# A change to a kernel

A Trainium2 kernel in raw Bass. Each change is traced through the code before it is run; then its result is given, and at the end why.

## The inputs

The reference program's inputs, by name, type and shape:

~~~text
L0_attn_x: float32 [4, 1024, 128]
L0_attn_slope_rate: float32 [8, 1, 1]
L0_attn_qkvu_w: float32 [512, 128]
L0_attn_qkvu_b: float32 [512]
L0_attn_out_w: float32 [128, 128]
L0_attn_out_b: float32 [128]
L0_attn_theta: float32 [8, 1, 16]
L0_ffn_wqkv: float32 [2, 128, 1536]
L0_ffn_q_scale: float32 [2, 64]
L0_ffn_k_scale: float32 [2, 64]
L0_ffn_wo: float32 [2, 512, 128]
L0_ffn_ln_g: float32 [2, 128]
L0_ffn_ln_b: float32 [2, 128]
L0_ffn_w1: float32 [2, 128, 682]
L0_ffn_b1: float32 [2, 682]
L0_ffn_w2: float32 [2, 341, 128]
L0_ffn_b2: float32 [2, 128]
L1_attn_wave_w: float32 [16, 128]
L1_attn_wave_b: float32 [16]
L1_attn_kernel_w: float32 [512, 128]
L1_attn_kernel_b: float32 [512]
L1_attn_out_w: float32 [128, 128]
L1_ffn_gate_w: float32 [128, 8]
L1_ffn_gate_b: float32 [8]
L1_ffn_w1: float32 [8, 128, 128]
L1_ffn_b1: float32 [8, 128]
L1_ffn_w2: float32 [8, 128, 128]
L1_ffn_b2: float32 [8, 128]
L1_ffn_w3: float32 [8, 128, 128]
L1_ffn_b3: float32 [8, 128]
~~~

## The kernel

This version passes the check below. Parts that the changes do not touch are left out, as marked.

~~~python
import math
from contextlib import ExitStack
import concourse.bass as bass
from concourse import mybir
F32 = mybir.dt.float32
BF16 = mybir.dt.bfloat16
I32 = mybir.dt.int32
U32 = mybir.dt.uint32
ALU = mybir.AluOpType
ACT = mybir.ActivationFunctionType
AXX = mybir.AxisListType.X
P = 128
B, N, D = 4, 1024, 128
T = N // P
BLK = 512
J = N // BLK
TB = BLK // P
LN_EPS = 1e-5
H, HD = 8, 16
G = 2
RMS_EPS = 1e-6
TWO_PI_HI, TWO_PI_MID, TWO_PI_LO = 6.28125, 0.0019350051879882812, 3.0199159819e-07
PI_IN = 3.1415925
ROUND = 12582912.0
LAYERS, HB, DH, WIN = 2, 8, 64, 64
INNER = HB * DH
PAIRS = HB // 2
HID = int(D * 4 * 2 / 3)
FB = -(-HID // P)
FW = [min(P, HID - P * i) for i in range(FB)]
HALF = P // 2
MASKED = -1e30
S, KS = 33, 64
CW = 2 * H + H * S
SC = 3
NCH = S // SC
CHUNKS = T * NCH
BCH = TB * NCH
GB = 7
LAG = 2
HALF_TABLE = 2 * NCH - 1
E_ = 8
EARLY = B - 1
def ap3(tensor_ap, dims):
    return bass.AP(tensor=tensor_ap.tensor, offset=tensor_ap.offset, ap=[tensor_ap.ap[0]] + [list(d) for d in dims])
def plan(steps):
    where, nxt, turns = {}, {}, {}
    for part_, b, what, *a in steps:
        for key, pool in KEYS[part_][what](*a):
            i = nxt.get(pool, 0)
            bank = pool[i % len(pool)]
            nxt[pool] = i + 1
            where[(b, *key)] = (bank, turns.get(bank, 0))
            turns[bank] = turns.get(bank, 0) + 1
    return where, turns
PROJ, SCORE, TURN, CB = ("pa", "c1", "pb"), ("sc",), ("ta", "tb"), ("c0", "c1")
FIRST_AT = (0.0, 27.61, 55.22, 82.83)
SECOND_AT = (0.0, 27.61, 55.22, 82.75)
TAIL_AT = 23.47
KIND = (0, 1, 1, 2)
TILE_AT = (
# ... lines 62 to 65 left out
OPENING_AT = (
# ... lines 67 to 70 left out
DENSE_AT = (
# ... lines 72 to 75 left out
HEAD_AT = (
# ... lines 77 to 80 left out
CHUNK = (0, 8, 9, 30, 45, 60, 75, 88)
CHUNK_AT = (
    (19.58, 21.76, 23.03, 28.75, 33.26, 37.55, 41.3, 45.64),
    (19.61, 21.7, 23.03, 28.75, 33.26, 37.54, 41.32, 45.64),
    (19.61, 21.73, 22.85, 28.57, 32.94, 37.47, 41.22, 45.56),
)
X_AHEAD = (0, 4)
FOLD_AT = -1.85
SUM_LAG = 0.43
AT = {
    "pe": {"dense": 0.01, "proj": -2.08, "P": 1.06, "O": 1.24, "turn": -0.54, "v": -0.28, "oT": 1.72, "opening": -0.14, "S": -0.14, "wo": 1.91},
    "act": {"dense": 0.12, "P": 1.12, "rn": -1.72, "X": 0.41, "turn": -0.44, "v": -0.17, "oT": 1.81, "opening": -0.06, "proj": -2.05},
    "dve": {"proj": -1.98, "O": 1.2, "rn": -1.73, "rot": -1.34, "wo": 1.8, "opening": -0.1, "R": 0.75, "S": -0.02, "dense": -0.03},
}
NORMS = (0, 1, 2, 3, 4, 6, 5, 7)
def norm_steps(m):
    return [("mean", m), ("var", m)]
def feed_forward_steps(l, j):
    return norm_steps(2 + 2 * l + j) + [("ff", l, j, f) for f in range(FB)] + [("down", l, j)]
def opening_steps():
    steps = [("zero",), ("xT",)] + [("kq", i) for i in range(2 * J * G)] + [("vu",), ("kt",), ("u",), ("KV",), ("E", 0), ("E", 1), ("heads", 0), ("E", 2), ("heads", 1)]
    steps += [("square", 0), ("E", 3), ("heads", 2), ("rms", 0), ("heads", 3), ("y", 0), ("square", 1), ("ao", 0), ("rms", 1), ("mean", 0), ("y", 1), ("var", 0), ("ao", 1)]
    return steps + [("mean", 1), ("shift", 0, 0), ("var", 1), ("shift", 0, 1)]
def first_times(e, b):
    at = AT[e]
    out = [(time + at["opening"], step) for time, step in zip(OPENING_AT[KIND[b]], opening_steps())]
    if b == 0 and e in ("pe", "dve"):
        out.append((FOLD_AT, ("fold",)))
    for l in range(LAYERS):
        for what, phase in at.items():
            if what not in ("wo", "opening", "dense"):
                out += [(TILE_AT[KIND[b]][T * l + t] + phase, (what, l, t)) for t in range(T)]
        for j in range(J):
            if e != "act":
                out.append((TILE_AT[KIND[b]][T * l + TB * j + TB - 1] + at["wo"], ("wo", l, j)))
            steps = feed_forward_steps(l, j)
            if l == LAYERS - 1:
                steps += norm_steps(6 + j)
            out += [(time + at["dense"], step) for time, step in zip(DENSE_AT[KIND[b]][J * l + j], steps)]
            if l == 0:
                out.append((out[-1][0] + 0.1, ("shift", 1, j)))
    return out
def chunk_time(b, n):
    k = max(i for i in range(len(CHUNK) - 1) if n >= CHUNK[i])
    at = CHUNK_AT[KIND[b]]
    return at[k] + (at[k + 1] - at[k]) * (n - CHUNK[k]) / (CHUNK[k + 1] - CHUNK[k])
def second_times(b):
    lag = {"acc": SUM_LAG, "cT": SUM_LAG + 0.05, "co": SUM_LAG + 0.1}
    out = []
    for j in range(J):
        out += list(zip(HEAD_AT[KIND[b]][j], second_head(j)))
    out.append((HEAD_AT[KIND[b]][0][-1], ("w", 0)))
    for what, *a in second_steps()[HEAD:]:
        if what not in ("x2t", "wk", "pos"):
            out.append((chunk_time(b, when(what, *a)) + lag.get(what, 0), (what, *a)))
    return out
def schedule(e):
    out = []
    for b in range(B):
        out += [(FIRST_AT[b] + time, ("first", b, *step)) for time, step in first_times(e, b)]
        out += [(SECOND_AT[b] + time, ("second", b, *step)) for time, step in second_times(b) if b < B - 1 or time < TAIL_AT]
    return [step for _, step in sorted(out, key=lambda x: x[0])] + tail_steps()
def when(what, *a):
    if what == "w":
        return NCH * (a[0] - 1) + NCH // 2
    return BCH * (a[0] + 1) - 1 if what in ("cT", "co") else a[0]
def second_head(j):
    return [("x2t", j)] + [("wk", t) for t in range(TB * j, TB * (j + 1))] + [("pos", j)]
def second_steps():
    steps = second_head(0) + [("w", 0)]
    for n in range(CHUNKS + LAG):
        if n < CHUNKS:
            steps.append(("g", n))
            if n % NCH == NCH // 2 and n // NCH + 1 < T:
                steps.append(("w", n // NCH + 1))
        if n >= LAG:
            steps.append(("acc", n - LAG))
            if (n - LAG + 1) % BCH == 0:
                j = (n - LAG) // BCH
                steps += [("cT", j), ("co", j)]
        if n == HALF_TABLE - GB:
            steps += second_head(1)
    return steps
HEAD = 2 + TB + 1
OUT_A = (T, T, T, TB)
POS, POS_IDX = 11, 8
CLEAR = 14
GATING_0 = (1, 3, 12)
GATING_AT = (16, 18, 22, 24, 30, 36, 50)
QE = E_ * EARLY * J
QL = QE + E_
QA = QL + E_
def expert_part(q):
    if q < QE:
        m, k = divmod(q, E_ * J)
        return k // J, m, k % J
    return (q - QE) % E_, EARLY, (q - QE) // E_
def gating_steps(m):
    return [("x3T", m, j) for j in range(J)] + [("lg", m, j) for j in range(J)] + [("soft", m), ("rank", m), ("iT", m)]
def moe_steps(q0, q1, stages):
    out = []
    for q in range(q0, q1 + max(stages.values())):
        for what, lag in stages.items():
            if q0 <= q - lag < q1:
                out.append((what, q - lag))
    return out
def merge(main, side):
    out, done = [], 0
    for i, step in enumerate(main):
        out.append(step)
        while done < len(side) and (done + 1) * len(main) <= (i + 1) * len(side):
            out.append(side[done])
            done += 1
    return out + side[done:]
def tail_steps():
    late = second_head(1)
    done = {step for time, step in second_times(B - 1) if time < TAIL_AT}
    second = [("second", B - 1, *x) for x in late + [x for x in second_steps() if x not in late] if x not in done]
    products = {"h1": 0, "h2": 1, "y": 2}
    beside = gating_steps(0)[:4]
    for i, step in enumerate(moe_steps(0, QE, {**products, "vs": 5})):
        beside.append(step)
        m, k = divmod(i, 4 * E_ * J)
        if m == 0 and k in GATING_0:
            beside.append(gating_steps(0)[4 + GATING_0.index(k)])
        if m + 1 < EARLY and k in GATING_AT:
            beside.append(gating_steps(m + 1)[GATING_AT.index(k)])
    beside += [("x3T", EARLY, 0), ("lg", EARLY, 0)] + moe_steps(QE, QL, products)
    last = moe_steps(QL, QA, products)
    behind = [("x3T", EARLY, 1), ("lg", EARLY, 1)] + last[:3] + [("soft", EARLY), ("rank", EARLY)]
    for i, step in enumerate(last[3:]):
        behind.append(step)
        if i % 2 and i < 2 * TB:
            behind.append(("wa", i // 2))
        if step[0] == "y" and step[1] >= QL + 2:
            behind.append(("ws", step[1] - 2))
        if i == 2 * TB:
            behind.append(("iT", EARLY))
    behind += [("ws", QA - 2), ("ws", QA - 1)]
    h = len([x for x in late if x not in done])
    k = len(second) - CLEAR
    return [("moe", B, "load")] + second[:h] + merge(second[h:k], [("moe", B, *x) for x in beside]) + second[k:] + [("moe", B, *x) for x in behind]
FIRST_KEYS = {
    "xT": lambda: [(("xT", j), PROJ) for j in range(J)],
    "kq": lambda i: [(("kq", i), PROJ)],
    "zero": lambda: [], "fold": lambda: [(("fold",), PROJ)],
    "vu": lambda: [(("vu", j), PROJ) for j in range(J)],
    "u": lambda: [(("u", j), PROJ) for j in range(J)],
    "square": lambda j: [],
    "rms": lambda j: [(("rms", j), PROJ)],
    "kt": lambda: [(("kt", p), TURN) for p in range(T // 2)],
    "KV": lambda: [(("KV", j), TURN) for j in range(J)],
    "E": lambda p: [(("E", p, r), (("pa", "pb", "ta", "tb")[r],)) for r in range(4)],
    "heads": lambda p: [(("att",), SCORE)] if p == 0 else [],
    "y": lambda j: [],
    "ao": lambda j: [(("ao", j), PROJ)],
    "mean": lambda m: [(("mean", m), PROJ)],
    "var": lambda m: [(("var", m), PROJ)],
    "shift": lambda l, j: [], "rn": lambda l, t: [], "rot": lambda l, t: [], "X": lambda l, n: [],
    "proj": lambda l, t: [(("qp", l, t), PROJ), (("kp", l, t), PROJ)],
    "v": lambda l, t: [(("vp", l, t), PROJ)],
    "turn": lambda l, t: [(("qT", l, t), TURN), (("kT", l, t), TURN)],
    "S": lambda l, t: [(("S", l, t), SCORE)],
    "P": lambda l, t: [(("PT", l, t, i), TURN) for i in range(2)],
    "R": lambda l, t: [],
# ... lines 246 to 251 left out
SECOND_KEYS = {
# ... lines 253 to 258 left out
MOE_BANKS = ("pa", "pb", "ta", "tb")
FINAL = ("c0", "c1", "pa", "pb", "ta", "tb", "sc", "sc")
MOE_KEYS = {
# ... lines 262 to 267 left out
KEYS = {"first": FIRST_KEYS, "second": SECOND_KEYS, "moe": MOE_KEYS}
def build(nc, A):
    where, turns = plan(schedule("pe"))
    with ExitStack() as ctx:
        def sb(name, shape, dt=F32):
            return ctx.enter_context(nc.sbuf_tensor(name, shape, dt))
        psum = {n: ctx.enter_context(nc.psum_tensor(n, [P, BLK], F32)) for n in ("pa", "pb", "ta", "tb", "c0", "c1")}
        psum["sc"] = ctx.enter_context(nc.psum_tensor("sc", [P, 2, BLK], F32))
# ... lines 276 to 306 left out
        def col(i, rows=P):
            return cols[0:rows, i:i + 1]
# ... lines 309 to 320 left out
        SIZE_A, SIZE_C = 11264, 10144
# ... lines 322 to 324 left out
        def part(which, *shape):
            n = 1
            for s in shape:
                n *= s
            at = used[which]
            used[which] = at + n
            v = (pool_c if which == "c" else pool_a)[:, at:at + n]
            if len(shape) == 1:
                return v
            names = " ".join(f"d{i}" for i in range(len(shape)))
            return v.rearrange(f"p ({names}) -> p {names}", **{f"d{i}": s for i, s in enumerate(shape)})
# ... lines 336 to 342 left out
        KV = part("a", T, D)
# ... lines 344 to 352 left out
        PT = part("b", 2, PAIRS, 2, P)
# ... lines 354 to 382 left out
        prT, wt = (gates[:, k].rearrange("p m (t e) -> p m t e", t=T) for k in (2, 3))
        fin = pool_c[:, 0:B * N].rearrange("p (t d) -> p t d", d=D)
        few = pool_c[:, B * N:B * N + 12 * B * T].rearrange("p (k c) -> p k c", c=B * T)
        fbn = few[:, 0:6, :].rearrange("p k c -> p (k c)").rearrange("p (t c) -> p t c", c=6)
        fmv = few[:, 6:8, :].rearrange("p k c -> p (k c)").rearrange("p (t c) -> p t c", c=2)
        frs, fnb, ftmp = few[:, 8:10, :], few[:, 10, :], few[:, 11, :]
        x3T = pool_a[:, 5 * N:9 * N].rearrange("p (m n) -> p m n", m=B)
        h1s = pool_a[:, 9 * N:10 * N].rearrange("p (a b) -> p a b", a=2)
# ... lines 391 to 396 left out
        def ys(q):
            if QE <= q < QL:
                return ys8[:, q - QE, :]
            return csy[:, (q - QL) % 4, :] if q >= QL + 4 else ys4[:, (q - QL if q >= QL else q) % 4, :]
        def indT(m, at, n):
            return (vm[0:E_] if m == EARLY else wq[0:E_, N * m:N * (m + 1)])[:, at:at + n]
# ... lines 403 to 405 left out
        def lgS(m):
            return (x1, xb)[m % 2][0:E_, 1:1 + N]
# ... lines 408 to 418 left out
        tables = [nc.dram_tensor(f"rows_of_x2_{i}", (N + 1, 2 * D), F32, kind="Internal").ap() for i in range(2)]
        x3_dram = nc.dram_tensor("x3_of_all", (B * N, D), F32, kind="Internal").ap()
        PER = {
# ... lines 422 to 429 left out
        SEM = {n: ctx.enter_context(nc.semaphore(n)) for n in PER}
        MOE = {n: ctx.enter_context(nc.semaphore(f"d_{n}")) for n in ("x3", "max", "exp", "rank", "relu", "experts", "weighted", "sum")}
        filled = {n: ctx.enter_context(nc.semaphore(f"{n}_filled")) for n in psum}
        drained = {n: ctx.enter_context(nc.semaphore(f"{n}_drained")) for n in psum}
        loaded0 = ctx.enter_context(nc.semaphore("first_weights_loaded"))
        loaded1 = ctx.enter_context(nc.semaphore("opening_weights_loaded"))
        loaded = ctx.enter_context(nc.semaphore("weights_loaded"))
        setup = {n: ctx.enter_context(nc.semaphore(f"setup_{n}")) for n in ("dve", "act", "pool", "ready")}
        last = {n: ctx.enter_context(nc.semaphore(f"final_{n}")) for n in ("filled", "vacc", "turned", "v8", "bn", "rstd", "newton", "out_a", "out_v", "stored")}
        def reach(eng, sem, value):
            if not isinstance(value, int) or value > 0:
                eng.wait_ge(sem, value)
                if not isinstance(value, int) and eng in (nc.gpsimd, nc.sync):
                    apart(eng)
        def apart(eng):
            eng.nop(nofuse=True)
        def norm(name, m):
            return ("a_" if m < 2 else "") + "ln_" + name, NORMS.index(m) - (0 if m < 2 else 2)
        def wait_norm(eng, name, m, b):
            sem, n = norm(name, m)
            wait(eng, sem, b, n + 1)
        def wait(eng, name, b, n):
            reach(eng, SEM[name], b * PER[name] + n)
        def wait_filled(eng, key, b):
            if b < 0:
                return
            bank, n = where[(b, *key)]
            reach(eng, filled[bank], n + 1)
            return psum[bank]
        def wait_drained(eng, key, b):
            if b >= 0:
                bank, n = where[(b, *key)]
                reach(eng, drained[bank], n + 1)
        def wait_free(eng, key, b):
            bank, n = where[(b, *key)]
            reach(eng, drained[bank], n)
            return psum[bank]
        def full(key, b):
            return filled[where[(b, *key)][0]]
        def empty(key, b):
            return drained[where[(b, *key)][0]]
        def moe_filled(eng, *key):
            return wait_filled(eng, key, B)
        def moe_drained(eng, *key):
            wait_drained(eng, key, B)
        def moe_free(eng, *key):
            return wait_free(eng, key, B)
        def moe_full(*key):
            return full(key, B)
        def moe_empty(*key):
            return empty(key, B)
        def run(eng, first, second, moe, order="pe"):
            for part_, b, *s in schedule(order):
                if part_ == "first":
                    first(b, *s)
                elif part_ == "second":
                    second(b, *s)
                else:
                    moe(*s)
        def chunk_added(eng, b, n):
            if n % BCH == BCH - 1:
                wait_filled(eng, ("sum", n // BCH), b)
            else:
                wait(eng, "c_acc", b, n + 1 - n // BCH)
        def attention_half(eng, b, j):
            if j:
                return wait_filled(eng, ("att",), b)[:, j, :]
            wait(eng, "a_att", b, 1)
            return psum["sc"][:, 0, :]
        def gel(l, j, f):
            return (lnc, lnq)[f % 2][:, (2 + 2 * l + j) % 2, :]
# ... lines 501 to 504 left out
        def at_start(b):
            return isinstance(b, int) and b == 0
        def final_psum(k):
            return psum["sc"][:, k % J, :] if FINAL[k] == "sc" else psum[FINAL[k]]
        block = ctx.enter_context(nc.Block())
        @block.sync
        def _(sp):
            sp.wait_ge(setup["ready"], 1)
            def first(b, what, *a):
                if what == "v":
                    l, n = a
                    if (l, n) == X_AHEAD and b < B - 1:
                        wait(sp, "a_y", b, 3)
                        sp.dma_start(xtok[:], A["batch"](A["x"], b + 1)).then_inc(SEM["x_loaded"], 16)
                    wait_drained(sp, ("vp", l, n), b)
                    i = T * l + n
                    for rows, at in ((slice(0, HALF), i % 3), (slice(HALF, P), (i + 1) % 3)):
                        sp.dma_start(vmix[rows, at], vring[rows, n % 2]).then_inc(SEM[f"b_mix{n % 2}"], 16)
# ... lines 523 to 541 left out
            def load_x3(m):
                for j in range(J):
                    sp.wait_ge(SEM[f"c_saved{j}"], 16 * (m + 1))
                if m:
                    moe_filled(sp, "x3T", m - 1, J - 1)
                else:
                    wait(sp, "a_y", B - 1, 3)
                sp.dma_start(xtok[:], A["batch"](x3_dram, m)).then_inc(MOE["x3"], 16)
            def moe(what, *a):
                if what == "load":
                    load_x3(0)
                    wait(sp, "b_qk", B - 1, LAYERS * T)
                    for e in range(E_):
                        sp.dma_start(mw[:, e, 0:3, :], A["experts"][e]).then_inc(MOE["experts"], 16)
                        sp.dma_start(mw[:, e, 3, :], A["everywhere"](A["b3"], D * e, D)).then_inc(MOE["experts"], 16)
                elif what == "x3T" and a[1] == J - 1 and a[0] + 1 < EARLY:
                    load_x3(a[0] + 1)
# ... lines 559 to 566 left out
            for i in range(B * J):
                g, j = divmod(i, J)
                sp.wait_ge(last["out_a"], sum(OUT_A[:g]) + (OUT_A[g] if j else TB))
                if j:
                    sp.wait_ge(last["out_v"], T * (g + 1) - sum(OUT_A[:g + 1]))
                sp.dma_start(A["outv"](i), fin[:, TB * i:TB * (i + 1), :]).then_inc(last["stored"], 16)
            for j in range(J):
                sp.wait_ge(SEM[f"c_saved{j}"], 16 * B)
            sp.wait_ge(last["stored"], 16 * B * J)
        @block.gpsimd
        def _(pool):
            pool.sem_inc(setup["ready"], 1)
            nc.gpsimd.memset(x1[:, 0:1], 0.0)
            nc.gpsimd.memset(xb[:, 0:1], 0.0)
            nc.gpsimd.memset(xm[:, 0:1], 0.0)
            nc.gpsimd.memset(keyT[:], 0.0)
            nc.gpsimd.memset(none[:], 0.0)
            nc.gpsimd.memset(vmix[:], 0.0)
            nc.gpsimd.memset(vacc[:], 0.0)
            nc.gpsimd.memset(ones[:], 1.0)
            nc.gpsimd.memset(meanw[:], 1.0 / D).then_inc(setup["pool"], 1)
            pool.wait_ge(setup["pool"], 1)
            def first(b, what, *a):
                pass
            def gather(b, n):
                if n == 0:
                    wait(pool, "c_table0", b, 48)
                if n % BCH == 0:
                    wait(pool, "c_pos", b, POS * (n // BCH) + POS_IDX)
                if n == HALF_TABLE:
                    wait(pool, "c_table1", b, 48)
                if n >= GB:
                    chunk_added(pool, b, n - GB)
                else:
                    chunk_added(pool, b - 1, CHUNKS - 1 - (CHUNKS - 1 - n) % GB)
                t, c = divmod(n, NCH)
                for s in range(SC):
                    pool.indirect_dma_start(
                        gat[:, n % GB, s, :], None, tables[b % 2],
                        bass.IndirectOffsetOnAxis(ap=idx[:, t, SC * c + s:SC * c + s + 1], axis=0),
                    ).then_inc(SEM[f"c_gather{n % GB}"], 16)
            def second(b, what, *a):
                if what == "pos" and a[0] == 0:
                    for n in range(GB - 1):
                        gather(b, n)
                elif what == "g":
                    n = a[0] + GB - 1
                    if n < CHUNKS:
                        gather(b, n)
            def moe(what, *a):
                pass
            run(pool, first, second, moe)
        @block.scalar
        def _(act):
            act.wait_ge(setup["ready"], 1)
            act.wait_ge(loaded0, 16 * n_first)
            def angles():
                act.wait_ge(setup["dve"], 8)
                for g in range(G):
                    nc.scalar.activation(csT[:, g, :], ang[:, g, :], ACT.Sin).then_inc(setup["act"], 1)
            def decays():
                act.wait_ge(loaded1, 16 * n_next)
                for h in range(H):
                    nc.scalar.activation(emask[:, h % 4, h // 4, :], tri, ACT.Exp, scale=slope[:, h:h + 1])
                nc.scalar.activation(es[:], slope_c[:], ACT.Exp).then_inc(setup["act"], 1)
            def log_exp():
                nc.scalar.preload_act_table_set("natural_log_exp_and_others")
            def copy_out(key, dst, b, view=None):
                src = wait_filled(act, key, b)
                nc.scalar.copy(dst, src[:, :] if view is None else view(src)).then_inc(empty(key, b), 1)
            def tiles(n):
                return lambda s: s[:, :].rearrange("p (a b) -> p a b", a=n)
            order = schedule("act")
            silu_follows = {tuple(x[1:]) for x, y in zip(order, order[1:]) if x[0] == y[0] == "second" and x[2] == "pos" and y[2] == "co"}
            def first(b, what, *a):
# ... lines 642 to 646 left out
                elif what == "kq":
# ... lines 648 to 650 left out
                    wait(act, "a_rot", b, i - 3)
                    nc.scalar.activation(silu4[:, i % 4, :], src[:, :], ACT.Silu, bias=kqb[:, i // 4, i % 2:i % 2 + 1]).then_inc(empty(("kq", i), b), 1)
                    if at_start(b) and i == 3:
                        angles()
# ... lines 655 to 661 left out
                elif what == "u":
                    for j in range(J):
                        src = wait_filled(act, ("u", j), b)
                        wait_drained(act, ("xT", J - 1), b)
                        nc.scalar.activation(uT[:, BLK * j:BLK * (j + 1)], src[:, :], ACT.Identity, bias=col(UB)).then_inc(empty(("u", j), b), 1)
                elif what == "square":
                    j, = a
# ... lines 669 to 671 left out
                elif what == "rms":
                    j, = a
                    src = wait_filled(act, ("rms", j), b)
                    nc.scalar.activation(lnq[:, j, :], src[:, :], ACT.Ln, bias=col(REPS)).then_inc(empty(("rms", j), b), 1)
                    wait_drained(act, ("rms", j), b)
                    nc.scalar.activation(lnq[:, j, :], lnq[:, j, :], ACT.Exp, scale=-0.5).then_inc(SEM["a_rstd"], 1)
                elif what == "mean":
                    m, = a
                    wait_drained(act, ("mean", m), b)
                    nc.scalar.activation(lnq[:, m % 2, :], lnc[:, m % 2, :], ACT.Square).then_inc(SEM[norm("square", m)[0]], 1)
                elif what == "var":
                    m, = a
                    src = wait_filled(act, ("var", m), b)
                    nc.scalar.activation(lnq[:, m % 2, :], src[:, :], ACT.Ln, bias=col(EPS)).then_inc(empty(("var", m), b), 1)
                    wait_drained(act, ("var", m), b)
                    nc.scalar.activation(lnq[:, m % 2, :], lnq[:, m % 2, :], ACT.Exp, scale=-0.5).then_inc(SEM[norm("rstd", m)[0]], 1)
                elif what == "proj":
                    l, n = a
# ... lines 690 to 694 left out
                elif what == "rn":
                    l, n = a
                    i = T * l + n
                    wait(act, "b_ss", b, 2 * i + 2)
                    nc.scalar.activation(ssq[:, n % 2, 1, :], ssq[:, n % 2, 0, :], ACT.Ln, scale=65536.0).then_inc(SEM["b_rn"], 1)
                    wait(act, "b_rn", b, 2 * i + 1)
                    nc.scalar.activation(ssq[:, n % 2, 1, :], ssq[:, n % 2, 1, :], ACT.Exp, bias=col(LN256), scale=-0.5).then_inc(SEM["b_rn"], 1)
                elif what == "v":
                    l, n = a
# ... lines 704 to 709 left out
                elif what == "X":
# ... lines 711 to 713 left out
                    for e in range(2):
                        for pr in range(PAIRS):
                            ins = nc.scalar.activation(prob[:, n % 2, pr, e, :], sc[:, e, P * pr:P * (pr + 1)], ACT.Exp,
                                                       bias=nmax[:, n % 2, e, pr:pr + 1], accum_out=rsum[:, n % 2, 2 * pr + e:2 * pr + e + 1])
                    ins.then_inc(empty(("S", l, n), b), 1)
                elif what == "P":
# ... lines 720 to 722 left out
                                 lambda s: s[:, :].rearrange("p (a e c) -> p a e c", a=2, e=2))
                elif what == "oT":
                    l, n = a
                    if n % TB == 0 and l + n:
                        wait_filled(act, ("wo", *divmod((T * l + n) // TB - 1, J)), b)
                    copy_out(("oT", l, n), oT[:, :, P * (n % TB):P * (n % TB + 1)], b, tiles(PAIRS))
                elif what == "ff":
                    l, j, f = a
                    w, key = FW[f], ("gate", l, j, f)
                    src = wait_filled(act, key, b)
                    if f == 2:
                        wait_drained(act, ("up", l, j, 0), b)
                    nc.scalar.activation(gel(l, j, f)[0:w], src[0:w, :], ACT.Gelu, bias=col(BG + FB * l + f, w)).then_inc(empty(key, b), 1)
                    if f == FB - 1:
                        log_exp()
            def second(b, what, *a):
                if what == "x2t":
                    j, = a
                    wait(act, f"c_saved{j}", b, 0)
                    copy_out(("x2t", j), x2tok[:, TB * j:TB * (j + 1), :], b, tiles(TB))
                elif what == "pos":
                    j, = a
                    ts = slice(TB * j, TB * (j + 1))
                    wait_drained(act, ("wk", TB * (j + 1) - 1), b)
                    wait(act, "c_pos", b - 1, POS * (j + 1))
                    nc.scalar.activation(wk[:, ts, 0:2 * H], wk[:, ts, 0:2 * H], ACT.Silu).then_inc(SEM["c_silu"], 1)
                    wait(act, "c_silu", b, 2 * j + 1)
                    nc.scalar.activation(sgt[:, 0, ts], wk[:, ts, 0:H], ACT.Tanh, scale=0.5).then_inc(SEM["c_act"], 1)
                    nc.scalar.activation(sgt[:, 1, ts], wk[:, ts, H:2 * H], ACT.Tanh).then_inc(SEM["c_act"], 1)
                    nc.scalar.activation(wk[:, ts, 2 * H:], wk[:, ts, 2 * H:], ACT.Silu).then_inc(SEM["c_silu"], 1)
                    if (b, "pos", j) not in silu_follows:
                        log_exp()
                elif what == "cT":
                    wait(act, "c_x3", b, TB * a[0])
                    copy_out(("sum", a[0]), cT[:, :], b)
                elif what == "co":
                    j, = a
                    src = wait_filled(act, ("co", j), b)
                    nc.scalar.activation(zc[:], src[:, :].rearrange("p (a b) -> p a b", a=TB), ACT.Silu).then_inc(empty(("co", j), b), 1)
                    log_exp()
                    token_rstd(SEM["c_rstd"], lambda: wait(act, "c_bn", b, T * (j + 1)), lambda: wait(act, "c_rstd", b, 2 * j + 1), TB * j)
            def moe(what, *a):
                if what == "x3T":
                    m, j = a
                    src = moe_filled(act, "x3T", m, j)
                    nc.scalar.copy(x3T[:, m, BLK * j:BLK * (j + 1)], src[:, :]).then_inc(moe_empty("x3T", m, j), 1)
                elif what == "lg":
                    m, j = a
                    src = moe_filled(act, "lg", m, j)
                    if j == 0 and m >= 2:
                        moe_filled(act, "pT", m - 2)
                    nc.scalar.activation(lgS(m)[:, BLK * j:BLK * (j + 1)], src[0:E_, :], ACT.Identity, bias=gb[:]).then_inc(moe_empty("lg", m, j), 1)
                elif what == "soft":
                    m, = a
                    act.wait_ge(MOE["max"], 3 * m + 1)
                    nc.scalar.activation(lgS(m), lgS(m), ACT.Exp, bias=lgs[:, m, 0:1], accum_out=lgs[:, m, 1:2]).then_inc(MOE["exp"], 1)
                elif what == "iT":
                    m, = a
                    for j in range(J):
                        src = moe_filled(act, "iT", m, j)
                        nc.scalar.copy(indT(m, BLK * j, BLK), src[0:E_, :]).then_inc(moe_empty("iT", m, j), 1)
                elif what == "h1":
                    q, = a
                    src = moe_filled(act, "h1", q)
                    nc.scalar.activation(h1s[:, q % 2, :], src[:, :], ACT.Relu, bias=col(C1 + expert_part(q)[0])).then_inc(moe_empty("h1", q), 1)
                elif what == "h2":
                    q, = a
                    src = moe_filled(act, "h2", q)
                    nc.scalar.activation(h2s[:, q % 2, :], src[:, :], ACT.Relu, bias=col(C2 + expert_part(q)[0])).then_inc(moe_empty("h2", q), 1)
                elif what == "y":
                    q, = a
                    moe_drained(act, "y", q)
                    nc.scalar.activation(ys(q), ys(q), ACT.Relu).then_inc(MOE["relu"], 1)
            def token_rstd(sem, stats, logs, at):
                ts = slice(at, at + TB)
                stats()
                nc.scalar.activation(rst[:, 0, ts], mv[:, ts, 1], ACT.Ln, bias=col(EPS)).then_inc(sem, 1)
                logs()
                nc.scalar.activation(rst[:, 1, ts], rst[:, 0, ts], ACT.Exp, scale=-0.5).then_inc(sem, 1)
            run(act, first, second, moe, "act")
            for g in range(B):
                ts = slice(T * g, T * (g + 1))
                act.wait_ge(last["bn"], 2 * T * (g + 1))
                nc.scalar.activation(frs[:, 0, ts], fmv[:, ts, 1], ACT.Ln, bias=col(EPS)).then_inc(last["rstd"], 1)
                act.wait_ge(last["rstd"], 2 * g + 1)
                nc.scalar.activation(frs[:, 1, ts], frs[:, 0, ts], ACT.Exp, scale=-0.5).then_inc(last["rstd"], 1)
                act.wait_ge(last["newton"], 5 * (g + 1))
                for t in range(OUT_A[g]):
                    i = T * g + t
                    nc.scalar.activation(fin[:, i, :], final_psum(i // TB)[:, P * (t % TB):P * (t % TB + 1)], ACT.Identity, bias=fnb[:, i:i + 1],
                                         scale=frs[:, 1, i:i + 1]).then_inc(last["out_a"], 1)
        @block.vector
        def _(dve):
            V = nc.vector
            dve.wait_ge(setup["ready"], 1)
            dve.wait_ge(loaded0, 16 * n_first)
            for g in range(G):
                V.tensor_scalar(ang[:, g, :], posr, col(TH + g), None, ALU.mult)
            V.tensor_copy(identb[:], ident[:]).then_inc(setup["dve"], 1)
            dve.wait_ge(setup["dve"], 1)
            V.tensor_scalar(kk[:, :, :], ang[:, :, :], col(PH), 0.15915494309189535, ALU.add, ALU.mult).then_inc(setup["dve"], 1)
            dve.wait_ge(setup["dve"], 2)
            V.tensor_scalar(kk[:, :, :], kk[:, :, :], ROUND, ROUND, ALU.add, ALU.subtract).then_inc(setup["dve"], 1)
            for i, part_of in enumerate((TWO_PI_HI, TWO_PI_MID, TWO_PI_LO)):
                dve.wait_ge(setup["dve"], 3 + i)
                V.scalar_tensor_tensor(ang[:, :, :], kk[:, :, :], -part_of, ang[:, :, :], ALU.mult, ALU.add).then_inc(setup["dve"], 1)
            dve.wait_ge(setup["dve"], 6)
            V.tensor_scalar(ang[:, :, :], ang[:, :, :], col(PH), PI_IN, ALU.add, ALU.min).then_inc(setup["dve"], 1)
            dve.wait_ge(setup["dve"], 7)
            V.tensor_scalar(ang[:, :, :], ang[:, :, :], -PI_IN, None, ALU.max).then_inc(setup["dve"], 1)
            def shift(dst, src, j, sem):
                V.tensor_copy(dst[0:64], src[0:64, 1 + BLK * j:1 + BLK * (j + 1)]).then_inc(SEM[sem], 1)
                V.tensor_copy(dst[64:P], src[64:P, BLK * j:BLK * (j + 1)]).then_inc(SEM[sem], 1)
            def block_of(x, j):
                return x[:, 1 + BLK * j:1 + BLK * (j + 1)]
            def polish(r, x, t, sem, done):
                V.scalar_tensor_tensor(t, x, -0.5, r, ALU.mult, ALU.mult).then_inc(sem, 1)
                done(1)
                V.tensor_tensor(t, t, r, ALU.mult).then_inc(sem, 1)
                done(2)
                V.scalar_tensor_tensor(r, t, 1.5, r, ALU.add, ALU.mult).then_inc(sem, 1)
                done(3)
            def first(b, what, *a):
                if what == "fold":
                    dve.wait_ge(loaded0, 16 * n_first)
                    src = wait_filled(dve, ("fold",), b)
                    for f, w in enumerate(FW):
                        own = ap3(cols[0:w, BG + f:], [[FB, 2 * LAYERS]])
                        ins = V.tensor_tensor(own, own, ap3(src[0:w, f:], [[FB, 2 * LAYERS]]), ALU.add)
                    ins.then_inc(empty(("fold",), b), 1)
                elif what == "zero":
                    wait_filled(dve, ("O", LAYERS - 1, T - 1), b - 1)
                    V.memset(vp[:], 0.0).then_inc(SEM["a_zero"], 1)
                elif what == "kq":
                    i, = a
                    j, g = i % 4 // 2, i % 2
                    if i == 0:
                        wait_filled(dve, ("vp", LAYERS - 1, T - 1), b - 1)
                    elif i == 4:
                        wait_filled(dve, ("S", LAYERS - 1, T - 1), b - 1)
                    wait_drained(dve, ("kq", i), b)
                    if at_start(b) and i == 0:
                        dve.wait_ge(setup["act"], G)
                    V.tensor_tensor((keyA, qryA)[i // 4][:, g, BLK * j:BLK * (j + 1)], silu4[:, i % 4, :],
                                    csT[:, g, BLK * j:BLK * (j + 1)], ALU.mult).then_inc(SEM["a_rot"], 1)
                elif what == "vu":
                    if at_start(b):
                        dve.wait_ge(loaded1, 16 * n_next)
                    wait(dve, "a_zero", b, 1)
                    for j in range(J):
                        src = wait_filled(dve, ("vu", j), b)
                        for k in range(2):
                            own = ap3(vp[:, TB * j, k, HD * k:], [[H * 2 * HD, TB], [4 * HD, H // 2], [1, HD]])
                            ins = V.tensor_tensor(own, ap3(src[:, HD * k:], [[D, TB], [2 * HD, H // 2], [1, HD]]),
                                                  ap3(vub[:, HD * k:], [[0, TB], [2 * HD, H // 2], [1, HD]]), ALU.add)
                        ins.then_inc(empty(("vu", j), b), 1)
                    if at_start(b):
                        dve.wait_ge(loaded, 16 * n_loads)
                        for l in range(LAYERS):
                            V.tensor_tensor(rot[:, l].rearrange("p t a b c -> p t (a b c)"), rbase,
                                            ap3(qkscale[:, l, :], [[0, T], [1, 256]]), ALU.mult)
                elif what == "KV":
                    wait_filled(dve, ("up", LAYERS - 1, J - 1, FB - 1), b - 1)
                    for j in range(J):
                        src = wait_filled(dve, ("KV", j), b)
                        V.tensor_tensor(KV[:, TB * j:TB * (j + 1), :].rearrange("p t (g c) -> p (t g) c", g=G),
                                        src[:, :].rearrange("p (a b) -> p a b", b=D // G),
                                        ap3(blockd[:], [[0, TB * G], [1, D // G]]), ALU.mult).then_inc(empty(("KV", j), b), 1)
                    wait_drained(dve, ("KV", J - 1), b)
                    V.memset(pre[:, 0, :], 0.0).then_inc(SEM["a_scan"], 1)
                    V.memset(suf[:, T - 1, :], 0.0).then_inc(SEM["a_scan"], 1)
# ... lines 894 to 1018 left out
            def normalize(b, l, t):
                i = T * l + t
                wait(dve, "b_rn", b, 2 * i + 2)
                polish(ssq[:, t % 2, 1, :], ssq[:, t % 2, 0, :], newt[:, 0:16], SEM["b_newton"], lambda k: wait(dve, "b_newton", b, 3 * i + k))
                for w, key in enumerate((("qp", l, t), ("kp", l, t))):
                    src = wait_filled(dve, key, b)
                    V.tensor_tensor(qn[:, t % 2, w, :].rearrange("p (h d) -> p h d", h=HB), src[:, :].rearrange("p (h d) -> p h d", h=HB),
                                    ap3(ssq[:, t % 2, 1, HB * w:HB * (w + 1)], [[1, HB], [0, DH]]), ALU.mult).then_inc(empty(key, b), 1)
            def rotate(b, l, t):
                i = T * l + t
                wait_drained(dve, ("kp", l, t), b)
                if i:
                    wait_filled(dve, ("kT", *divmod(i - 1, T)), b)
                own = qn[:, t % 2]
                V.tensor_tensor(r2.rearrange("p w h (s d) -> p w h s d", s=2), bass.AP(tensor=own.tensor, offset=own.offset + 32, ap=[own.ap[0], [INNER, 2], [DH, HB], [-32, 2], [1, 32]]),
                                ap3(rot[:, l, t, 1, 0, :], [[DH, 2], [0, HB], [32, 2], [1, 32]]), ALU.mult).then_inc(SEM["b_sin"], 1)
                wait(dve, "b_sin", b, i + 1)
                V.tensor_tensor(own.rearrange("p w (h d) -> p w h d", h=HB), own.rearrange("p w (h d) -> p w h d", h=HB),
                                ap3(rot[:, l, t, 0, 0, :], [[DH, 2], [0, HB], [1, DH]]), ALU.mult).then_inc(SEM["b_qk"], 1)
            def token_polish(at, sem, done):
                ts = slice(at, at + TB)
                V.tensor_scalar(rst[:, 0, ts], mv[:, ts, 1], LN_EPS, None, ALU.add).then_inc(sem, 1)
                done(1)
                polish(rst[:, 1, ts], rst[:, 0, ts], newt[:, 0:TB], sem, lambda k: done(1 + k))
# ... lines 1043 to 1103 left out
                        weigh(E_ * i + e, QE + e, i, E_ * (i - 1) + e)
                elif what == "ws":
                    q, = a
                    dve.wait_ge(MOE["relu"], q + 1)
                    for i in range(TB):
                        n = E_ * TB + TB * (q - QL) + i
                        weigh(n, q, i, n - 1 if i else E_ * (TB - 1) + q - QL)
                elif what == "y":
                    q, = a
                    src = moe_filled(dve, "y", q)
                    V.tensor_tensor(ys(q).rearrange("p (t c) -> p t c", t=TB), src[:, :].rearrange("p (t c) -> p t c", t=TB),
                                    ap3(mw[:, expert_part(q)[0], 3, :], [[0, TB], [1, D]]), ALU.add).then_inc(moe_empty("y", q), 1)
            def weigh(n, q, i, last_of):
                e, m, j = expert_part(q)
                y, w = ys(q)[:, P * i:P * (i + 1)], wt[:, m, TB * j + i, e:e + 1]
                if last_of < 0:
                    ins = V.tensor_scalar(wsum[:, e, :], y, w, None, ALU.mult)
                else:
                    dve.wait_ge(MOE["weighted"], last_of + 1)
                    ins = V.scalar_tensor_tensor(wsum[:, e, :], y, w, wsum[:, e, :], ALU.mult, ALU.add)
                ins.then_inc(MOE["weighted"], 1)
            def positions(b, j):
                ts = slice(TB * j, TB * (j + 1))
                p4, l4, f4 = pos[:], lo[:], frac.rearrange("p (t s) c -> p t s c", t=T)[:, ts]
                wait(dve, "c_act", b, 2 * (j + 1))
                wait(dve, "c_w", b - 1, TB * (j + 1))
                def step(i, ins):
                    ins.then_inc(SEM["c_pos"], 1)
                    wait(dve, "c_pos", b, POS * j + i)
                def spread(k):
                    return ap3(fp[:, k, ts], [[1, TB], [0, S]])
                step(1, V.tensor_reduce(fp[:, 0:2, ts], sgt[:, 0:2, ts], AXX, ALU.add))
                step(2, V.tensor_scalar(fp[:, 2, ts], fp[:, 0, ts], 7.5 / H, 8.5, ALU.mult, ALU.add))
                step(3, V.scalar_tensor_tensor(fp[:, 3, ts], fp[:, 1, ts], 16.0 / H, base[:, ts], ALU.mult, ALU.add))
                step(4, V.tensor_tensor(p4, ap3(sidx[:], [[0, TB], [1, S]]), spread(2), ALU.mult))
                step(5, V.tensor_tensor(p4, p4, spread(3), ALU.add))
                step(6, V.tensor_scalar(p4, p4, 0.0, N - 1.0, ALU.max, ALU.min))
                step(7, V.tensor_scalar(l4, p4, 0.5, ROUND, ALU.subtract, ALU.add))
                wait(dve, f"c_gather{(BCH * (j + 1) - 1) % GB}", b - 1, 16 * SC * ((BCH * (j + 1) - 1) // GB + 1))
                step(POS_IDX, V.tensor_scalar(idx[:, ts], l4, ROUND, 1.0, ALU.subtract, ALU.add))
                step(9, V.scalar_tensor_tensor(f4[:, :, :, 1], l4, ROUND, p4, ALU.subtract, ALU.subtract))
                step(10, V.tensor_scalar(f4[:, :, :, 0], f4[:, :, :, 1], 1.0, None, ALU.add))
                V.tensor_scalar(f4[:, :, :, 1], f4[:, :, :, 1], -1.0, None, ALU.mult).then_inc(SEM["c_pos"], 1)
            def ranks(m):
                other = ap3(prT[:, m], [[E_, T], [0, E_], [1, E_]])
                own = ap3(prT[:, m], [[E_, T], [1, E_], [0, E_]])
                moe_drained(dve, "pT", m)
                def step(i, ins):
                    ins.then_inc(MOE["rank"], 1)
                    dve.wait_ge(MOE["rank"], 7 * m + i)
                step(1, V.tensor_tensor(rk1, other, own, ALU.is_gt))
                step(2, V.tensor_tensor(rk2, other, own, ALU.is_equal))
                step(3, V.tensor_tensor(rk2, rk2, ap3(ties[:], [[0, T], [E_, E_], [1, E_]]), ALU.mult))
                step(4, V.tensor_tensor(rk1, rk1, rk2, ALU.add))
                step(5, V.tensor_reduce(cnt[:, m], rk1.rearrange("p t e f -> p (t e) f"), AXX, ALU.add))
                step(6, V.tensor_scalar(ind[:, m], cnt[:, m], 1.5, None, ALU.is_lt))
                V.tensor_tensor(wt[:, m], ind[:, m].rearrange("p (t e) -> p t e", t=T), prT[:, m], ALU.mult).then_inc(MOE["rank"], 1)
            run(dve, first, second, moe, "dve")
            dve.wait_ge(MOE["sum"], 1)
            V.tensor_copy(vacc[:], psum["sc"][:, 0, 0:E_]).then_inc(last["vacc"], 1)
            dve.wait_ge(last["turned"], 1)
            V.tensor_copy(v8[:], psum["sc"][0:E_, 1, 0:D]).then_inc(last["v8"], 1)
            def final_bank(i):
                return final_psum(i // TB)[:, P * (i % TB):P * (i % TB + 1)]
            def final_stats(g):
                dve.wait_ge(last["filled"], g + 1)
                for i in range(T * g, T * (g + 1)):
                    V.bn_stats(fbn[:, i, :], final_bank(i)).then_inc(last["bn"], 1)
                dve.wait_ge(last["bn"], 2 * T * g + T)
                for i in range(T * g, T * (g + 1)):
                    V.bn_aggr(fmv[:, i, :], fbn[:, i, :]).then_inc(last["bn"], 1)
            def final_norm(g):
                ts = slice(T * g, T * (g + 1))
                dve.wait_ge(last["rstd"], 2 * g + 2)
                V.tensor_scalar(frs[:, 0, ts], fmv[:, ts, 1], LN_EPS, None, ALU.add).then_inc(last["newton"], 1)
                dve.wait_ge(last["newton"], 5 * g + 1)
                polish(frs[:, 1, ts], frs[:, 0, ts], ftmp[:, ts], last["newton"], lambda k: dve.wait_ge(last["newton"], 5 * g + 1 + k))
                V.scalar_tensor_tensor(fnb[:, ts], fmv[:, ts, 0], -1.0, frs[:, 1, ts], ALU.mult, ALU.mult).then_inc(last["newton"], 1)
                for i in range(T * g + OUT_A[g], T * (g + 1)):
                    V.tensor_scalar(fin[:, i, :], final_bank(i), fmv[:, i, 0:1], frs[:, 1, i:i + 1], ALU.subtract, ALU.mult).then_inc(last["out_v"], 1)
            for g in range(B):
                final_stats(g)
                if g:
                    final_norm(g - 1)
            final_norm(B - 1)
        @block.tensor
        def _(pe):
            pe.wait_ge(setup["ready"], 1)
            pe.wait_ge(loaded0, 16 * n_first)
            pe.wait_ge(setup["pool"], 1)
            pe.wait_ge(setup["dve"], 1)
            PE = nc.tensor
            mm = PE.matmul
            def turn_tiles(out, src, n=TB):
                for i in range(n):
                    ins = PE.transpose(out[:, P * i:P * (i + 1)], src(i), ident[:])
                return ins
            def first(b, what, *a):
                if what == "xT":
                    wait(pe, "x_loaded", b, 16)
                    for j in range(J):
                        out = wait_free(pe, ("xT", j), b)
                        turn_tiles(out, lambda i: xtok[:, TB * j + i, :]).then_inc(full(("xT", j), b), 1)
                elif what == "kq":
                    i, = a
                    w, j, g = i // 4, i % 4 // 2, i % 2
                    wait_drained(pe, ("xT", j), b)
                    if i < 2:
                        apart(pe)
                    out = wait_free(pe, ("kq", i), b)
                    mm(out[:, :], wkq[:, w, P * g:P * (g + 1)], xin[:, BLK * j:BLK * (j + 1)], start=True, stop=True).then_inc(full(("kq", i), b), 1)
                elif what == "vu":
                    if at_start(b):
                        pe.wait_ge(loaded1, 16 * n_next)
                    for j in range(J):
                        out = wait_free(pe, ("vu", j), b)
                        for i in range(TB):
                            t = TB * j + i
                            ins = mm(out[:, P * i:P * (i + 1)], xin[:, P * t:P * (t + 1)], wvu[:, 0:D], start=True, stop=True)
                        ins.then_inc(full(("vu", j), b), 1)
                elif what == "u":
                    for j in range(J):
                        out = wait_free(pe, ("u", j), b)
                        mm(out[:, :], wvu[:, D:2 * D], xin[:, BLK * j:BLK * (j + 1)], start=True, stop=True).then_inc(full(("u", j), b), 1)
                elif what == "kt":
                    for p in range(T // 2):
                        wait(pe, "a_rot", b, 2 * (p // 2) + 2)
                        out = wait_free(pe, ("kt", p), b)
                        turn_tiles(out, lambda i: keyA[:, i % 2, P * (2 * p + i // 2):P * (2 * p + i // 2 + 1)]).then_inc(full(("kt", p), b), 1)
                elif what == "KV":
                    for j in range(J):
                        wait_drained(pe, ("vu", j), b)
                        wait_drained(pe, ("kt", 2 * j + 1), b)
                        apart(pe)
                        out = wait_free(pe, ("KV", j), b)
                        for t in range(TB * j, TB * (j + 1)):
                            for g in range(G):
                                c = P * (t % TB) + 64 * g
                                v = ap3(vp[:, t, TB * g, 0:], [[4 * HD, 2], [3 * HD, 2], [1, HD]])
                                ins = mm(out[:, c:c + 64], ktok[:, t, P * g:P * (g + 1)], v, start=True, stop=True)
                        ins.then_inc(full(("KV", j), b), 1)
                elif what == "E":
                    p, = a
                    wait(pe, "a_rot", b, 4 + 2 * (p // 2) + 2)
                    outs = [wait_free(pe, ("E", p, r), b) for r in range(4)]
                    for i in range(2):
                        for g in range(G):
                            c, t = 2 * P * i + P * g, 2 * p + i
                            for r in range(4):
                                ins = mm(outs[r][:, c:c + P], keyA[32 * r:32 * r + 32, g, P * t:P * (t + 1)],
                                         qryA[32 * r:32 * r + 32, g, P * t:P * (t + 1)], start=True, stop=True)
                                if i == 1 and g == G - 1:
                                    ins.then_inc(full(("E", p, r), b), 1)
                elif what == "heads":
                    p, = a
                    wait(pe, "a_state", b, G)
                    att = wait_free(pe, ("att",), b)
                    em = em0 if p % 2 else silu4
                    wait_drained(pe, ("E", p, 3), b)
                    j = p // 2
                    if p % 2 == 0:
                        mm(att[:, j, :], identb[:], ap3(none[:], [[0, BLK]]), start=True, stop=False, skip_group_check=True)
                    for i in range(2):
                        t = 2 * p + i
# ... lines 1268 to 1387 left out
            def block_of(x, j):
                return x[:, 1 + BLK * j:1 + BLK * (j + 1)]
# ... lines 1390 to 1499 left out
            def final_tiles(g):
                return [(final_psum(J * g + j)[:, P * i:P * (i + 1)], BLK * j + P * i) for j in range(J) for i in range(TB)]
            def final_rows(g):
                for out, at in final_tiles(g):
                    PE.matmul(out, x3T[:, g, at:at + P], ident[:], start=(at % BLK == 0), stop=False, is_transpose=True, skip_group_check=True)
            def final_sums(g):
                for out, at in final_tiles(g):
                    ins = mm(out, indT(g, at, P), v8[:], start=False, stop=(at % BLK == BLK - P), skip_group_check=True)
                ins.then_inc(last["filled"], 1)
# ... lines 1509 to 1525 left out
def kernel(**inputs):
# ... lines 1527 to 1542 left out
    def pad(a, n, axis):
        width = [(0, 0)] * a.ndim
        width[axis] = (0, n - a.shape[axis])
        return np.pad(a, width)
# ... lines 1547 to 1560 left out
    phase = np.tile(np.repeat(np.array([np.pi / 2, 0.0], np.float32), HD), 4).reshape(P, 1)
# ... lines 1562 to 1600 left out
    for name, a in host.items():
        arrays[f"in_{name}"] = a
        dram[name] = nc.dram_tensor(f"in_{name}", a.shape, mybir.dt.from_np(a.dtype), kind="ExternalInput").ap()
    out = nc.dram_tensor("out", (B, N, D), F32, kind="ExternalOutput").ap()
    def everywhere(row, n):
        return bass.AP(tensor=row.tensor, offset=row.offset, ap=[[0, P], [1, n]])
# ... lines 1607 to 1621 left out
    def batch_of(t, b):
        rows_ = t[b * N:(b + 1) * N] if isinstance(b, int) else t[bass.ds(b * N, N)]
        return rows_.rearrange("(t p) d -> p t d", p=P)
    A = {"x": dram["x"].rearrange("b n d -> (b n) d"), "loads": loads, "batch": batch_of, "flat": lambda t: t,
# ... lines 1626 to 1632 left out
~~~

## The check

Each version is built for the chip and then run in the instruction-level simulator with its race detector on. The run must end, and the outputs must be finite and agree with the reference within bounds. A version can fail by a data race, a semaphore race, a deadlock, NaN or inf, wrong values, a read of memory that it has not written, or a refusal by the build. The simulator fills memory that was never written with NaN and refuses most reads of bytes that still belong to an earlier tile. The race detector takes semaphore waits and drains, with what follows from them, as order. Queue order serves between TensorE's matmuls and transposes, except in the row-tile case below; on another engine it does not order a compute instruction's write after an earlier compute instruction's read, whatever the distance. It also counts as data races, when nothing orders them, two engines on one PSUM bank and 32-partition quadrant, reads included; two matmuls from different row tiles of one tiling mode into one bank and quadrant; and two Pool instructions in which different Q7 cores both read or both write the same 16 partitions, the cores being counted from each operand's start partition. A wait on an engine's compute instruction covers its earlier compute instructions. Most reads of SBUF or PSUM bytes last written under another tensor's name are refused, padding included.

## Change 1, to the kernel above

~~~diff
--- before.py
+++ after.py
@@ -162,7 +162,7 @@
             steps += second_head(1)
     return steps
 HEAD = 2 + TB + 1
-OUT_A = (T, T, T, TB)
+OUT_A = (T, TB, TB, TB)
 POS, POS_IDX = 11, 8
 CLEAR = 14
 GATING_0 = (1, 3, 12)
@@ -800,17 +800,21 @@
                 logs()
                 nc.scalar.activation(rst[:, 1, ts], rst[:, 0, ts], ACT.Exp, scale=-0.5).then_inc(sem, 1)
             run(act, first, second, moe, "act")
+            def final_out(g):
+                act.wait_ge(last["newton"], 5 * (g + 1))
+                for t in range(OUT_A[g]):
+                    i = T * g + t
+                    nc.scalar.activation(fin[:, i, :], final_psum(i // TB)[:, P * (t % TB):P * (t % TB + 1)], ACT.Identity, bias=fnb[:, i:i + 1],
+                                         scale=frs[:, 1, i:i + 1]).then_inc(last["out_a"], 1)
             for g in range(B):
                 ts = slice(T * g, T * (g + 1))
                 act.wait_ge(last["bn"], 2 * T * (g + 1))
                 nc.scalar.activation(frs[:, 0, ts], fmv[:, ts, 1], ACT.Ln, bias=col(EPS)).then_inc(last["rstd"], 1)
                 act.wait_ge(last["rstd"], 2 * g + 1)
                 nc.scalar.activation(frs[:, 1, ts], frs[:, 0, ts], ACT.Exp, scale=-0.5).then_inc(last["rstd"], 1)
-                act.wait_ge(last["newton"], 5 * (g + 1))
-                for t in range(OUT_A[g]):
-                    i = T * g + t
-                    nc.scalar.activation(fin[:, i, :], final_psum(i // TB)[:, P * (t % TB):P * (t % TB + 1)], ACT.Identity, bias=fnb[:, i:i + 1],
-                                         scale=frs[:, 1, i:i + 1]).then_inc(last["out_a"], 1)
+                if g:
+                    final_out(g - 1)
+            final_out(B - 1)
         @block.vector
         def _(dve):
             V = nc.vector
@@ -1181,10 +1185,12 @@
                 V.scalar_tensor_tensor(fnb[:, ts], fmv[:, ts, 0], -1.0, frs[:, 1, ts], ALU.mult, ALU.mult).then_inc(last["newton"], 1)
                 for i in range(T * g + OUT_A[g], T * (g + 1)):
                     V.tensor_scalar(fin[:, i, :], final_bank(i), fmv[:, i, 0:1], frs[:, 1, i:i + 1], ALU.subtract, ALU.mult).then_inc(last["out_v"], 1)
-            for g in range(B):
+            final_stats(0)
+            for g in range(1, B - 1):
                 final_stats(g)
-                if g:
-                    final_norm(g - 1)
+                final_norm(g - 1)
+            final_norm(B - 2)
+            final_stats(B - 1)
             final_norm(B - 1)
         @block.tensor
         def _(pe):
~~~

### Trace

1. Hunks.
- `OUT_A` becomes (8,4,4,4): splits the `fin` writes between ACT and DVE; touches `out_a`, `out_v`, SP's store waits.
- ACT: the output loop becomes `final_out(g)`, delayed one group; touches `newton`, `bn`, `rstd`, `frs`, `fnb`, `final_psum`.
- DVE: order becomes stats0, stats1, norm0, stats2, norm1, norm2, stats3, norm3; touches `filled`, `bn`, `rstd`, `newton`, `out_v`.

2. Banks. `FINAL` gives g0: c0, c1; g1: pa, pb; g2: ta, tb; g3: `psum["sc"][:, k % J, :]`, k=6,7, halves 0 and 1, each 512 fp32, one bank apiece. All eight banks are distinct, so PE needs no bank freed by an earlier final group. PE's calls (lines 1509-1525) are left out.

3. SP counts. `out_a` totals after each group: 8, 12, 16, 20. `out_v`: 0, 4, 8, 12.
- i=0: `out_a`≥4. i=1: ≥8, `out_v`≥8−8=0.
- i=2: ≥12, tiles 8-11 by ACT. i=3: ≥12, `out_v`≥16−12=4, tiles 12-15 by DVE.
- i=5: ≥16, `out_v`≥24−16=8. i=7: ≥20, `out_v`≥32−20=12.
Every wait equals the count that covers its tiles. Each semaphore has one incrementing engine, so no semaphore race arises here.

4. Deadlock? ACT order: R0, R1, O0, R2, O1, R3, O2, O3, where Rg waits `bn`≥16(g+1) and Og waits `newton`≥5(g+1). norm(g) waits `rstd`≥2g+2.
stats0 (bn 16) → R0 (rstd 2); stats1 (32) → R1 (4); norm0 (newton 5) → O0; stats2 (48) → R2 (6); norm1 (10) → O1; norm2 needs rstd 6, given by R2 (newton 15); stats3 (64) → R3 (8); O2 needs 15, met; norm3 (20) → O3. stats3 needs `filled`≥4 from PE, whose printed `final_sums` waits on neither `out_a` nor `out_v`. No cycle. The `bn` counts follow g in order: 2·8·g+8 inside stats, unchanged.

5. Do ACT and DVE meet on one bank? The Trainium skill, PSUM — Partial Sum Buffer, says two engines on one bank and quadrant collide even when both read.
- O0 reads c0, c1; DVE's loop `range(T*g+OUT_A[g], T*(g+1))` is empty for g=0. DVE's stats0 reads precede via `newton`≥5, which covers earlier DVE instructions.
- O1 reads i//TB = 2 (pa); norm1 reads i=12..15, bank 3 (pb). Stats1 on pa is covered by `newton`≥10.
- O2 reads ta; norm2 reads tb. O3 reads sc half 0; norm3 reads half 1.
- The stats of later groups read other banks.
Closed by `act.wait_ge(last["newton"], 5 * (g + 1))` and the bank split.

6. `frs` across engines. Rg writes `frs[:,0,ts]`, `frs[:,1,ts]`; norm(g) overwrites `frs[:,0,ts]` after `rstd`≥2g+2, which covers the Exp's read. Slices `ts` differ per group, so R(g+1) running ahead of Og touches other bytes. Og reads `fnb` and `frs[:,1]` after the fifth `newton` increment, the `fnb` write. DVE's output reads `frs[:,1,i]`, written by polish's last step, followed by `done(3)`: `newton`≥5g+4. `fmv[:,i,0:1]` comes from `bn_aggr`; R(g) waited `bn`≥16(g+1) and norm(g) waited on R(g)'s `rstd`. Ordered.

7. New DVE reads of pb and tb against PE writes: `dve.wait_ge(last["filled"], g + 1)` in stats(g) precedes norm(g). Ordered. Operands: one PSUM tensor input and two fp32 SBUF pointer scalars, legal on VectorE.

8. New DVE writes of `fin` tiles 12-15 and 20-23, `pool_c` columns 1536-2047 and 2560-3071. Who used these bytes earlier, and is DVE's write ordered after those reads? The other `pool_c` aliases are left out. The printed chain: previously ACT wrote these tiles after `newton`≥5(g+1). That wait carried DVE's knowledge up to the `fnb` write. DVE at that point has waited `newton`≥5g+4, covering all its own earlier instructions except the `fnb` op, which touches `few` only (columns 4096 onward). DVE also waited `rstd`≥2g+2, covering every ACT instruction up to Rg's Exp together with ACT's earlier waits, and `filled`≥g+1 for PE. In the old code ACT's only waits after that Exp were the `newton` one. So DVE's write has every order that ACT's had. The new R order delays O(g−1) past Rg, but O(g−1) writes other tiles. No new gap.

9. ACT's remaining `fin` writes for g=0, 1 and 2 now come later than before, after more waits (`bn`≥16(g+2)), so they only gain order. Neighbours: R(g+1)'s Ln and Exp, then Identity; no shared bytes. norm1 followed directly by norm2: `ftmp[:, ts]` slices are disjoint; norm2's `newton` waits start at 11 with 10 already counted. `fin` is written in full: tiles 0-7, 8-11 and 12-15, 16-19 and 20-23, 24-27 and 28-31, each once.

10. Moving norm2 before stats3: norm2 needs R2, which follows O0 on ACT, needing `newton` 5, given earlier by norm0. Already met in step 4. Arithmetic for DVE tiles is (x−mean)·rstd, equal to ACT's x·rstd+fnb with fnb = −mean·rstd.

11. Weighing. Counts match, no cycle exists, banks stay split, every tile is written. The riskiest new access is DVE's write of `fin` tiles 12-15 over earlier `pool_c` data, closed by `dve.wait_ge(last["rstd"], 2 * g + 2)` with the `newton` waits, and its read of pb beside ACT's read of pa, which are separate banks. The version should pass.

Verdict before the run: it passes the check (chance of passing: 88 in 100).

### Result

The version passed the check.

## Why change 1 passed

A near version failed with a data race:

~~~text
PsumBankConflict: PSUM bank conflict (core 0): Activation READ(pb) and the earlier DVE READ(pb) both use PSUM bank 1, partitions 0-31, and nothing orders them: the earlier instruction is DVE instruction #2134 and engine Activation is only synchronized with DVE instructions through #2131.
[cut]
~~~

From that version to this one:

~~~diff
--- before.py
+++ after.py
@@ -163,5 +163,5 @@
     return steps
 HEAD = 2 + TB + 1
-OUT_A = (T, TB + 1, TB + 1, TB)
+OUT_A = (T, TB, TB, TB)
 POS, POS_IDX = 11, 8
 CLEAR = 14
~~~

The tightest place is the split of each group's PSUM tiles between ACT and DVE. `final_out(g)` reads `final_psum(i // TB)` for `t in range(OUT_A[g])`; `final_norm(g)` reads `final_bank(i)` for `range(T * g + OUT_A[g], T * (g + 1))`. ACT starts after `act.wait_ge(last["newton"], 5 * (g + 1))`, which covers DVE up to the `fnb` write but not the output loop behind it, so for g=1 and g=3 both engines may read PSUM at once.

`OUT_A = (T, TB, TB, TB)` puts the split on a bank edge, since TB = 4 tiles fill one bank. For g=1 ACT reads tiles 8-11 (pa) and DVE 12-15 (pb); for g=2, ta and tb. The earlier `(T, T, T, TB)` was protected the same way.

The near version's `TB + 1` gives ACT tiles 8-12. Tile 12 has `12 // TB` = 3, which is pb, where DVE reads tiles 13-15. The message reports that pair of reads on pb: ACT is ordered through #2131, likely the `fnb` write, and #2134 is likely tile 15.

The rule comes from the Trainium skill, PSUM — Partial Sum Buffer: two engines on one bank and quadrant collide, reads and disjoint columns included. The message agrees. The chip was not run.

The trace in hindsight. The forecast was right. Step 5 decided it: it mapped O1 to pa and norm1's tiles 12-15 to pb, likewise ta/tb and the two halves of `sc`, and applied the read-against-read bank rule. The near version's message confirms that this split was the real risk.

Step 8 claims too much with "DVE's write has every order that ACT's had". In the old code `final_norm(2)` ran after `final_stats(3)`, so ACT's wait for `newton`≥15 also carried `filled`≥4; the new norm2 runs before stats3, so DVE's writes of tiles 20-23 carry only `filled`≥3. The pass shows that the check needed no more. The totals of step 3 (8, 12, 16, 20 and 0, 4, 8, 12) and the waits of step 4 recount correctly.

Steps 2 and 4 rested on PE's left-out final calls, and step 8 on the left-out `pool_c` aliases. The pass settles for the simulator that no deadlock and no unordered `fin` write arose there.

To carry over. When a change moves the split of PSUM tiles between ScalarE and VectorE, map each tile index to its bank. Check that the split falls on a bank edge, or that a wait covers the other engine's reads of the shared bank.
